# A change to a kernel

A Trainium2 kernel in raw Bass. Each change is traced through the code before it is run; then its result is given, and at the end why.

## The inputs

From the reference program:

~~~python
kernel_name = 'mk_flamingo_gated_d1_seqx_r4_d77ec5'
~~~

The reference program's inputs, by name, type and shape:

~~~text
x: float32 [4, 512, 512]
itok_BxS_13_99985: int32 [4, 512]
ctx_2048: float32 [4, 512, 512]
g_xattn: float32 [1]
g_ffn: float32 [1]
L0_ffn_w_gate: float32 [2048, 512]
L0_ffn_w_up: float32 [2048, 512]
L0_ffn_w_down: float32 [512, 2048]
~~~

## The kernel

This version passes the check below. Parts that the changes do not touch are left out, as marked.

~~~python
from contextlib import ExitStack
import concourse.bass as bass
from concourse import mybir
F32 = mybir.dt.float32
F32R = mybir.dt.float32r
BF16 = mybir.dt.bfloat16
I32 = mybir.dt.int32
I8 = mybir.dt.int8
ALU = mybir.AluOpType
ACT = mybir.ActivationFunctionType
AX_X = mybir.AxisListType.X
P = 128
T = 2048
D = 512
F = 2048
E = 4
NT = T // P
DC = D // P
FC = F // P
NQ = F // 512
VOCAB = 25000
# ... lines 22 to 28 stand in the diff
MAGIC = 12582912.0
HAD_SCALE = float(F) ** -0.5
C_TRI, C_SUM, C_RANK = 0, P // 2, P
C_IOTA, C_ID, C_H, C_ONE = P, 2 * P, 3 * P, 4 * P
C_TOK, C_ROW = 5 * P, 5 * P + NT
C_PART, C_N = 5 * P + 2 * NT, 5 * P + 2 * NT + 4
# ... lines 35 to 37 left out
class Steps:
    def __init__(self, eng, sem, base=0):
        self.eng, self.sem, self.base, self.n = eng, sem, base, 0
    def did(self, ins):
        ins.then_inc(self.sem, 1)
        self.n += 1
        return self.n
    def wait(self, number=None):
        self.eng.wait_ge(self.sem, self.base + (self.n if number is None else number))
def gated_moe_bitnet_kernel(nc, x, ids, ctxt, wgate, wup, wdown, gates, consts, out):
    with ExitStack() as persistent:
        def sb(name, shape, dt, stack=persistent):
            return stack.enter_context(nc.sbuf_tensor(name, shape, dt))
        def sem(name):
            return persistent.enter_context(nc.semaphore(name))
        cst = sb("cst", [P, C_N], F32)
        ident = cst[:, C_ID:C_ID + P]
        had = cst[:, C_H:C_H + P]
# ... lines 56 to 89 left out
        stage = sb("stage", [P, 4, 4 * D], F32, early)
# ... lines 91 to 124 left out
        weight = sb("weight", [P, NI], F32, early)
        tile_tab = sb("tile_tab", [P, NI], I32, early)
        exp_tab = sb("exp_tab", [P, NI], I32, early)
# ... lines 128 to 134 stand in the diff
        late = ExitStack()
        xqT = sb("xqT", [P, 2, DC, P], BF16, late)
        sg = sb("sg", [P, 2, 512], F32, late)
# ... lines 138 to 145 stand in the diff
        yq = sb("yq", [P, 2, F], BF16, late)
        y8 = sb("y8", [P, 2, 512], I8, late)
        yqT = sb("yqT", [P, NQ, 4, P], BF16, late)
        ymax_part = sb("ymax_part", [P, 2, 4], F32, late)
        ymax = sb("ymax", [P, 2], F32, late)
        yamax = sb("yamax", [P, 2], F32, late)
        yrec = sb("yrec", [P, 2], F32, late)
        yqs = sb("yqs", [P, 2], F32, late)
        out_s = sb("out_s", [P, NT], F32, late)
        res = sb("res", [P, 2, D], F32, late)
        late.close()
        bank = [persistent.enter_context(nc.psum_tensor(f"bank{b}", [P, 512], F32)) for b in range(8)]
        ps_xT, ps_h, ps_aT, ps_y, ps_rank, ps_order, ps_wsum = (bank[b] for b in (0, 1, 2, 3, 4, 5, 6))
        ps_y_last = bank[4]
        ps_gate, ps_up, ps_mT, ps_had, ps_down = bank[0], (bank[1], bank[2]), (bank[3], bank[5]), bank[4], (bank[6], bank[7])
        end_had = (ps_had, ps_up[0])
# ... lines 162 to 179 left out
        wscale_set, wround_set, wq_set = sem("wscale_set"), sem("wround_set"), sem("wq_set")
        fstats_set, frstd_set, xq_set = sem("fstats_set"), sem("frstd_set"), sem("xq_set")
        xamax_set, factors_set, xn2_set, xqs_set, xround_set = map(
            sem, ("xamax_set", "factors_set", "xn2_set", "xqs_set", "xround_set"))
        factor_c_set = sem("factor_c_set")
        pick_tile_set, row_picks_set = sem("pick_tile_set"), sem("row_picks_set")
        xrec_set, yamax_set, yrec_set = map(sem, ("xrec_set", "yamax_set", "yrec_set"))
        xqT_set = sem("xqT_set")
        gate_done, up_done, sg_set, prod_set = sem("gate_done"), sem("up_done"), sem("sg_set"), sem("prod_set")
        mixed_set, mT_done, mT_set = sem("mixed_set"), sem("mT_done"), sem("mT_set")
        had_done, y_set = sem("had_done"), sem("y_set")
# ... lines 191 to 197 stand in the diff
        res_free = sem("res_free")
        block = persistent.enter_context(nc.Block())
        W_DRAM = (wgate, wup, wdown)
        @block.sync
        def _(sp):
            sp.dma_start(idt[:, :], ids).then_inc(in_ids, 16)
            sp.dma_start(cst[:, 0:C_RANK], consts[:, 0:C_RANK]).then_inc(in_rank, 16)
            sp.dma_start(cst[:, C_RANK:C_N], consts[:, C_RANK:C_N]).then_inc(in_small, 16)
            sp.dma_start(gate_in[:, :], gates).then_inc(in_gate, 16)
            for e in range(E):
                if e == E - 1:
                    sp.wait_ge(gathered[1], 16)
                sp.dma_start(stage[:, e, :], ctxt[:, e, :]).then_inc(in_slot[e], 16)
            for w in range(3):
                for c in range(4):
                    if w == 0:
                        sp.wait_ge(ct_lo_set, c + 1)
                        sp.wait_ge(h_done, FIRST)
                    else:
                        sp.wait_ge(wround_set, 4 * (w - 1) + c + 1)
                    sp.dma_start(stage[:, c, :], W_DRAM[w][:, c, :]).then_inc(in_slot[c], 16)
# ... lines 219 to 226 stand in the diff
            def turn_y(t, m):
                if t == NT - 2:
                    sp.wait_ge((yq_end_set, yq_end_act)[m // 2], m % 2 + 1)
                else:
                    sp.wait_ge(yq_set, t * NQ + (m + 1))
                if t >= 1:
                    sp.wait_ge(down_done, (t - 1) * NQ + (m + 1))
                sp.dma_start_transpose(yqT[:, m, :, :], yq[:, t % 2, 512 * m:512 * (m + 1)]).then_inc(yqT_set[m], 16)
# ... lines 235 to 249 left out
        def _(pool):
# ... lines 251 to 255 left out
            def gather(t):
                pool.indirect_dma_start(out=xs[:, t, :], out_offset=None, in_=x,
                                        in_offset=bass.IndirectOffsetOnAxis(ap=order[:, t:t + 1], axis=0),
                                        bounds_check=T - 1).then_inc(gathered[min(t, 6)], 16)
            def item_scale(k, n):
                b = k % 2
                pool.wait_ge(stats_set, k + 1)
                nc.gpsimd.tensor_scalar(item_var[:, b:b + 1], item_mv[:, b, 1:2], 1.0, LN_EPS, ALU.mult,
                                        ALU.add).then_inc(pool_step, 1)
                pool.wait_ge(pool_step, n + 1)
                nc.gpsimd.tensor_tensor(item_rstd[:, b:b + 1], item_var[:, b:b + 1], neg_half[:, :],
                                        ALU.pow).then_inc(rstd_set, 1)
                return n + 1
            for t in range(3):
# ... lines 270 to 285 stand in the diff
                pool.wait_ge(fstats_set, t + 1)
                nc.gpsimd.tensor_scalar(ffn_var[:, b:b + 1], ffn_mv[:, b, 1:2], 1.0, LN_EPS, ALU.mult,
                                        ALU.add).then_inc(pool_step, 1)
                pool.wait_ge(pool_step, n + 1)
                nc.gpsimd.tensor_tensor(ffn_rstd[:, b:b + 1], ffn_var[:, b:b + 1], neg_half[:, :],
                                        ALU.pow).then_inc(pool_step, 1)
                pool.wait_ge(pool_step, n + 2)
                nc.gpsimd.tensor_scalar(ffn_shift[:, b:b + 1], ffn_mv[:, b, 0:1], ffn_rstd[:, b:b + 1], -1.0,
                                        ALU.mult, ALU.mult).then_inc(frstd_set, 1)
                return n + 2
# ... lines 296 to 307 left out
            def ffn_factors(t):
                b = t % 2
                pool.wait_ge(xamax_set, t + 1)
                if t >= 2:
                    pool.wait_ge(sg_set, NQ * (t - 1))
                nc.gpsimd.tensor_scalar(gate_s[:, b:b + 1], xamax[:, b:b + 1], gate_c[:, :], 1.0, ALU.mult, ALU.mult)
                nc.gpsimd.tensor_scalar(up_s[:, t:t + 1], xamax[:, b:b + 1], up_c[:, :], 1.0, ALU.mult,
                                        ALU.mult).then_inc(factors_set, 1)
            def half_sum(t):
                b = t % 2
                pool.wait_ge(mixed_set, t + 1)
                pool.dma_start(mixed[:, b, 0, :, :], mixed[:, b, 2, :, :], accum_op=ALU.add).then_inc(sum_done, 16)
            for k in range(5, NI):
# ... lines 321 to 334 stand in the diff
                    pool.wait_ge(res_set, r + 1)
                    pool.indirect_dma_start(out=out, in_=res[:, r % 2, :], in_offset=None,
                                            out_offset=bass.IndirectOffsetOnAxis(ap=order[:, r:r + 1], axis=0),
                                            bounds_check=T - 1).then_inc(stored[r % 2], 16)
                    if r >= 1:
                        pool.wait_ge(stored[(r - 1) % 2], 16 * ((r - 1) // 2 + 1))
# ... lines 341 to 347 stand in the diff
        @block.tensor
        def _(pe):
            def f32_transposes(bank_, src, done):
                for c in range(4):
                    last = nc.tensor.transpose(bank_[:, c * P:(c + 1) * P], src(c), ident)
                last.then_inc(done, 1)
# ... lines 354 to 361 left out
            for half in range(2):
                pe.wait_ge(picks_set, 2 + half)
                for t in range(NT // 2 * half, NT // 2 * (half + 1)):
                    last = nc.tensor.matmul(ps_wsum[:, 0:2 * NT], pick_row[:, t, :],
# ... lines 366 to 376 left out
            def product(bank_, lhs_hi, lhs_lo, e, done):
                last = None
# ... lines 379 to 462 left out
            def gate_up(t, b, n):
# ... lines 464 to 468 left out
                for c in range(DC):
                    last = nc.tensor.matmul(ps_gate[:, :], xqT[:, b, c, :],
# ... lines 471 to 475 left out
                for c in range(DC):
                    last = nc.tensor.matmul(ps_up[n % 2][:, :], xqT[:, b, c, :],
# ... lines 478 to 480 left out
            def mix_transposes(t, b, n):
                if n == 0:
                    pe.wait_ge(mixed_set, t + 1)
                if n == 2:
                    pe.wait_ge(sum_done, t * 16 + 16)
                f32_transposes(ps_mT[n % 2], lambda c: mixed[:, b, 1 - n // 2, 4 * (n % 2) + c, :], mT_done)
            def hadamard(t, n, bank_):
                pe.wait_ge(mT_set, t * NQ + n + 1)
                for c in range(4):
                    last = nc.tensor.matmul(bank_[:, c * P:(c + 1) * P], mT[:, n % 2, c, :], had, start=True, stop=True)
                last.then_inc(had_done, 1)
            def down_product_int(t, b, m):
                pe.wait_ge(yqT_set[m], t * 16 + 16)
                for g in range(4):
                    block_ = (m + 2) % NQ * 4 + g
                    last = nc.tensor.matmul(ps_down[b][:, :], yqT[:, m, g, :], wq[:, 2, block_ * D:(block_ + 1) * D],
                                            start=(m == 0 and g == 0), stop=(m == 3 and g == 3))
                last.then_inc(down_done, 1)
            def body(t, b, gu=True, had_=True, down=True, down_last=True):
# ... lines 500 to 511 stand in the diff
                            pe.wait_ge(y_set, q)
                        hadamard(t - 2, n, ps_had)
                    if y_quarter:
# ... lines 515 to 535 stand in the diff
                    if n >= 2:
                        pe.wait_ge(mT_set, B * NQ + n - 1)
                    mix_transposes(B, B % 2, n)
                def had_b(n):
                    pe.wait_ge(y_set, B * NQ + n - 1)
                    hadamard(B, n, end_had[n % 2])
# ... lines 542 to 547 left out
                mix(2)
                mix(3)
# ... lines 550 to 569 stand in the diff
                down_product_int(B, B % 2, 0)
                down_product_int(B, B % 2, 1)
                y_transposes(0)
                y_transposes(1)
                down_product_int(B, B % 2, 2)
                y_transposes(2)
                down_product_int(B, B % 2, 3)
                y_transposes(3)
                for m in range(NQ):
                    pe.wait_ge((yT_dve_set, yT_act_set)[m % 2], m // 2 + 1)
                    for g in range(4):
                        block_ = (m + 2) % NQ * 4 + g
                        last = nc.tensor.matmul(ps_down_last[:, :], yT_end[:, m, g, :],
                                                wq[:, 2, block_ * D:(block_ + 1) * D],
# ... lines 584 to 589 stand in the diff
                    last = nc.tensor.matmul(ps_yT[m][:, g * P:(g + 1) * P], yq[:, (NT - 1) % 2, cols], ident_bf[:, :],
                                            start=True, stop=True)
                last.then_inc(yT_done, 1)
            for t in range(1, 4):
                if t == 3:
                    pe.wait_ge(wq_set, 12)
                body(t, t % 2, had_=t >= 2, down=t >= 3, down_last=False)
# ... lines 597 to 604 left out
        def _(act_e):
# ... lines 606 to 610 left out
            nc.scalar.activation(pick_part[:, :, 1, :], pick_tile[:, :, :], ACT.Copy,
                                 scale=cst[:, C_PART:C_PART + 1]).then_inc(row_picks_set, 1)
# ... lines 613 to 620 left out
            def silu_h(k):
                act_e.wait_ge(h_done, k + 1)
                nc.scalar.activation(sil, (first_h[k] if k < FIRST else ps_h)[:, :], ACT.Silu).then_inc(sil_set, 1)
            def a_upper(k):
                act_e.wait_ge(aT_done, k + 1)
                nc.scalar.activation(aT_hi[:, :], ps_aT[:, :], ACT.Copy).then_inc(aT_hi_set, 1)
            def weight_abs(w, c):
                act_e.wait_ge(in_slot[c], w * 16 + 32)
                if w == 2:
                    act_e.wait_ge(wq_set, 4 + c + 1)
                nc.scalar.activation(wq[:, 2, c * F:(c + 1) * F], stage[:, c, :], ACT.Abs,
                                     accum_out=wabs[:, c:c + 1]).then_inc(wabs_set, 1)
# ... lines 633 to 639 stand in the diff
                ct_upper(e)
            x_upper(0, 0)
# ... lines 642 to 645 left out
            def ln_normalise(t, b):
                act_e.wait_ge(frstd_set, t + 1)
                nc.scalar.activation(xn2[:, b, :], xs[:, ds(t), :].rearrange("p a n -> p (a n)"), ACT.Identity,
                                     scale=ffn_rstd[:, b:b + 1], bias=ffn_shift[:, b:b + 1]).then_inc(xn2_set, 1)
            def ln_round(t, b):
                act_e.wait_ge(xqs_set, t + 1)
                nc.scalar.activation(xn2[:, b, :], xn2[:, b, :], ACT.Copy, bias=MAGIC,
                                     scale=xqs[:, b:b + 1]).then_inc(xround_set, 1)
            def first_silu(n):
# ... lines 655 to 659 left out
                nc.scalar.activation(sg[:, n % 2, :], first_gate[n % 2][:, :], ACT.Silu,
                                     scale=gate_s[:, 0:1]).then_inc(sg_set, 1)
            for k in range(1, NI):
# ... lines 663 to 685 left out
                if k == 13:
                    ln_round(0, 0)
                    ln_normalise(1, 1)
                if k == NI - 3:
                    first_silu(1)
# ... lines 691 to 696 stand in the diff
                    act_e.wait_ge(yq_set, q - 1)
                nc.scalar.activation(y8[:, m % 2, :], y[:, b, 512 * m:512 * (m + 1)], ACT.Copy,
                                     scale=yqs[:, b:b + 1]).then_inc(yround_set, 1)
            def y_widen(t, b, m):
                act_e.wait_ge(yround_set, t * NQ + m + 1)
                nc.scalar.activation(yq[:, b, 512 * m:512 * (m + 1)], y8[:, m % 2, :], ACT.Copy).then_inc(yq_set, 1)
            def mT_evacuate(t, n):
                q = t * NQ + n
                act_e.wait_ge(mT_done, q + 1)
                if not (isinstance(q, int) and q < 2):
                    act_e.wait_ge(had_done, q - 1)
                nc.scalar.activation(mT[:, n % 2, :, :].rearrange("p c m -> p (c m)"), ps_mT[n % 2][:, :],
                                     ACT.Copy).then_inc(mT_set, 1)
            def y_evacuate(t, b, n, bank_):
                act_e.wait_ge(had_done, t * NQ + n + 1)
                nc.scalar.activation(y[:, b, 512 * n:512 * (n + 1)], bank_[:, :], ACT.Copy).then_inc(y_set, 1)
            def body(t, b, gu=True, had_=True, rnd=True, rnd_last=True, xt=True):
                for n in range(NQ):
                    rounding, t_rnd, b_rnd = (rnd, t - 3, 1 - b) if n >= 1 else (rnd_last, t - 4, b)
                    m = (n - 1) % NQ
                    if had_:
                        mT_evacuate(t - 2, n)
                    if rounding and n != 1:
                        y_round(t_rnd, b_rnd, m)
                    if gu:
                        q = t * NQ + n
                        act_e.wait_ge(gate_done, q + 1)
                        if not (isinstance(q, int) and q < 2):
                            act_e.wait_ge(prod_set, q - 1)
                        if n == 0:
                            act_e.wait_ge(factors_set, t + 1)
                        nc.scalar.activation(sg[:, n % 2, :], ps_gate[:, :], ACT.Silu,
                                             scale=gate_s[:, b:b + 1]).then_inc(sg_set, 1)
                    if rounding and n == 1:
                        act_e.wait_ge(yqs_set, t_rnd + 1)
# ... lines 732 to 748 stand in the diff
                    act_e.wait_ge(yqs_set, t + 1)
                if i < 2:
                    act_e.wait_ge(yq_set, (NT - 2) * NQ)
                else:
                    act_e.wait_ge(yq_end_act, i - 1)
                nc.scalar.activation(y8[:, i % 2, :], y[:, b, 512 * m:512 * (m + 1)], ACT.Copy,
                                     scale=yqs[:, b:b + 1]).then_inc(yround_set, 1)
                act_e.wait_ge(yround_set, (NT - 2) * NQ + i + 1)
                act_e.wait_ge(yqT_set[m], t * 16 - 16)
                nc.scalar.activation(yq[:, b, 512 * m:512 * (m + 1)], y8[:, i % 2, :],
                                     ACT.Copy).then_inc(yq_end_act, 1)
            def drain():
                Z, A, B, C = NT - 4, NT - 3, NT - 2, NT - 1
# ... lines 762 to 764 left out
                mT_evacuate(B, 0)
                mT_evacuate(B, 1)
                integers(Z, 3)
                y_evacuate(B, B % 2, 0, end_had[0])
                y_evacuate(B, B % 2, 1, end_had[1])
                act_e.wait_ge(yqs_set, A + 1)
                integers(A, 0)
                mT_evacuate(B, 2)
                mT_evacuate(B, 3)
# ... lines 774 to 804 stand in the diff
                    body(t + b, b)
# ... lines 806 to 813 stand in the diff
            tt, ts, stt = nc.vector.tensor_tensor, nc.vector.tensor_scalar, nc.vector.scalar_tensor_tensor
            st = Steps(dve, dve_step)
# ... lines 816 to 820 left out
            st.wait()
            st.did(ts(member[:, 0, :], member[:, 1, :], -1.0, 1.0, ALU.mult, ALU.add))
            for e in range(1, E - 1):
                last = tt(member[:, e, :], member[:, e, :], member[:, e + 1, :], ALU.subtract)
            last.then_inc(member_set, 1)
            def ct_lower(e):
                dve.wait_ge(ct_hi_set, e + 1)
                hi = ct_hi[:, e * DC:(e + 1) * DC, :].rearrange("p c n -> p (c n)")
                lo = ct_lo[:, e * DC:(e + 1) * DC, :].rearrange("p c n -> p (c n)")
                tt(lo, stage[:, e, :], hi.bitcast(F32), ALU.subtract).then_inc(ct_lo_set, 1)
# ... lines 831 to 947 left out
            ct_lower(0)
            ct_lower(1)
# ... lines 950 to 954 left out
            dve.wait_ge(gathered[3], 16)
            stats(3, 1, st)
# ... lines 957 to 964 stand in the diff
                s.did(nc.vector.bn_stats(ffn_stats[:, b, :], rows(t)))
            def ln_aggregate(t, b, s):
                s.wait()
                nc.vector.memset(spacer[:, :], 0.0)
                nc.vector.bn_aggr(ffn_mv[:, b, :], ffn_stats[:, b, :]).then_inc(fstats_set, 1)
            def ln_max(t, b, s):
                dve.wait_ge(xn2_set, t + 1)
                return s.did(nc.vector.tensor_reduce(xmax[:, b:b + 1], xn2[:, b, :], AX_X, ALU.max,
                                                     apply_absolute_value=True))
            def ln_clip(b, s, max_step):
                s.wait(max_step)
                ts(xamax[:, b:b + 1], xmax[:, b:b + 1], Q_EPS, None, ALU.max).then_inc(xamax_set, 1)
            def ln_reciprocal(t, b):
                dve.wait_ge(xamax_set, t + 1)
                nc.vector.reciprocal(xrec[:, b:b + 1], xamax[:, b:b + 1]).then_inc(xrec_set, 1)
            def ln_quantise(t, b):
                dve.wait_ge(xround_set, t + 1)
                if not (isinstance(t, int) and t < 2):
                    dve.wait_ge(xqT_set, t * 16 - 16)
                ts(xq[:, b, :], xn2[:, b, :], MAGIC, QB - 1, ALU.subtract, ALU.min).then_inc(xq_set, 1)
            def weight_scale(w):
                own = slice(w, w + 1)
                dve.wait_ge(wsum_done, w + 1)
                st.did(nc.vector.tensor_reduce(wsum[:, own], ps_wsum[:, 0:4], AX_X, ALU.add))
                st.wait()
                st.did(ts(wmean[:, own], wsum[:, own], 1.0 / (D * F), Q_EPS, ALU.mult, ALU.max))
                st.wait()
                nc.vector.reciprocal(wscale[:, own], wmean[:, own]).then_inc(wscale_set, 1)
# ... lines 993 to 998 stand in the diff
                ln_clip(b, st, step)
                ln_reciprocal(t, b)
                dve.wait_ge(xrec_set, t + 1)
                ts(xqs[:, b:b + 1], xrec[:, b:b + 1], QB, 1.0, ALU.mult, ALU.mult).then_inc(xqs_set, 1)
            def multiply(t, b, n):
                dve.wait_ge(sg_set, t * NQ + (n + 1))
                dve.wait_ge(up_done, t * NQ + (n + 1))
# ... lines 1006 to 1011 stand in the diff
                src = (prod[:, b, :, :], bfly[:, :, :], prod[:, b, :, :])[n]
                src = src.rearrange("p (g two h) m -> p g two (h m)", two=2, h=2 ** n)
                if n == 2:
                    dst = mixed[:, b, 0:3:2, :, :].rearrange("p g (two h) m -> p g two (h m)", two=2)
                else:
                    dst = (bfly[:, :, :], prod[:, b, :, :])[n]
                    dst = dst.rearrange("p (g two h) m -> p g two (h m)", two=2, h=2 ** n)
                return tt(dst[:, :, half], src[:, :, 0], src[:, :, 1], ALU.subtract if half else ALU.add)
            for k in range(2, NI):
# ... lines 1021 to 1026 left out
                if k + 1 < NI:
# ... lines 1028 to 1032 left out
                if k == 13:
                    ln_scale_first(0, 0)
                if k == NI - 4:
# ... lines 1036 to 1045 stand in the diff
                update(k - 1, tau=tau_update)
                if more:
                    dve.wait_ge(item_done, k)
                    normalise(k + 2, b, tau_next)
                if k == 14:
                    ln_quantise(0, 0)
                if k == NI - 3:
                    multiply(0, 0, 0)
                a_lower(k)
                if k in (10, 11):
                    dve.wait_ge(item_done, k)
                    ln_stats(k - 10, k - 10, st)
                    ln_aggregate(k - 10, k - 10, st)
# ... lines 1059 to 1067 stand in the diff
                    st.did(ts(gate_c[:, :], wmean[:, 0:1], 1.0 / QB, None, ALU.mult))
                    st.did(ts(up_c[:, :], wmean[:, 1:2], HAD_SCALE / QB, None, ALU.mult))
                    ts(down_c[:, :], wmean[:, 2:3], tanh_g[:, 1:2], 1.0 / QB, ALU.mult,
                       ALU.mult).then_inc(factor_c_set, 1)
# ... lines 1072 to 1085 stand in the diff
                dve.wait_ge(y_set, t * NQ + end)
                return s.did(nc.vector.tensor_reduce(ymax_part[:, b, part:part + 1], y[:, b, 512 * first:512 * end],
                                                     AX_X, ALU.max, apply_absolute_value=True))
            def y_max_all(b, s, part_step, parts=2):
                s.wait(part_step)
                return s.did(nc.vector.tensor_reduce(ymax[:, b:b + 1], ymax_part[:, b, 0:parts], AX_X, ALU.max))
            def y_clip(t, b, s, max_step):
                dve.wait_ge(factors_set, t + 1)
                s.wait(max_step)
# ... lines 1095 to 1098 left out
            def finish(t, b, bank_=None):
                dve.wait_ge(down_done, t * NQ + NQ)
                dve.wait_ge(res_free, t + 1)
                stt(res[:, b, :], (ps_down[b] if bank_ is None else bank_)[:, :], out_s[:, ds(t)], rows(t), ALU.mult, ALU.add).then_inc(res_set, 1)
            def body(t, b, s, gu=True, bf=True, ym=True, rnd=True, fin=True, ln=True, ln2=True):
                o = 1 - b
                for n in range(NQ):
                    if ln and n == 2:
                        ln_reciprocal(t + 1, o)
                    if ln and n == 3:
                        ln_quantise(t + 1, o)
                    if rnd and n == 0 and gu:
                        y_step = y_max(t - 3, o, 1, (2, 4), s)
                    if bf:
                        if n == 0:
                            dve.wait_ge(prod_set, (t - 1) * NQ + NQ)
                        else:
                            s.wait(bfly_step)
                        if n == 2 and not (isinstance(t, int) and t < 3):
                            dve.wait_ge(mT_done, (t - 3) * NQ + NQ)
                        if n < 3:
                            s.did(butterfly(o, n, 0))
                    if rnd and n == 0 and not gu:
                        y_step = y_max(t - 3, o, 1, (2, 4), s)
                    if rnd and n == 1:
                        y_reciprocal(t - 3, o)
                    if fin and n == 3:
                        finish(t - 4, b)
                    if bf:
                        if n == 3:
                            butterfly(o, n, 1).then_inc(mixed_set, 1)
                        else:
                            bfly_step = s.did(butterfly(o, n, 1))
                    if rnd and n == 0:
                        y_step = y_max_all(o, s, y_step)
                    if ln and n == 1:
                        max_step = ln_max(t + 1, o, s)
                    if ln2 and n == 3:
                        ln_stats(t + 2, b, s)
                    if ym and n == 2:
                        y_max(t - 2, b, 0, (0, 2), s)
                    if gu:
                        multiply(t, b, n)
                    if ln and n == 1:
                        ln_clip(o, s, max_step)
                    if ln2 and n == 3:
                        ln_aggregate(t + 2, b, s)
                    if rnd and n == 0:
                        y_clip(t - 3, o, s, y_step)
# ... lines 1148 to 1162 left out
            def drain():
                Z, A, B, C = NT - 4, NT - 3, NT - 2, NT - 1
                c = C % 2
                dve.wait_ge(prod_set, C * NQ + NQ)
                st.did(butterfly(c, 0, 0))
                step = y_max(A, A % 2, 1, (2, 4), st)
                level = st.did(butterfly(c, 0, 1))
                end_scales(A, step, 2)
                for n in (1, 2):
                    st.wait(level)
                    if n == 2:
# ... lines 1174 to 1183 stand in the diff
                dve.wait_ge(yqs_set, B + 1)
                for m in range(2):
                    y_integers(B, B % 2, m)
# ... lines 1187 to 1193 stand in the diff
                dve.wait_ge(yqs_set, C + 1)
                for m in (0, 2):
                    y_integers(C, c, m)
# ... lines 1197 to 1199 left out
                    nc.vector.tensor_copy(yT_end[:, m, :, :].rearrange("p g t -> p (g t)"),
                                          ps_yT[m][:, :]).then_inc(yT_dve_set, 1)
                finish(B, B % 2)
# ... lines 1203 to 1227 stand in the diff
            base, per = st.n, st.n - before
            with dve.Fori(2, NT // 2 - 1) as pair:
                for b in range(2):
                    t = pair * 2
                    s = Steps(dve, dve_step, (t + (b - 4)) * per + base)
                    body(t + b, b, s)
# ... lines 1234 to 1283 left out
~~~

## The check

Each version is built for the chip and then run in the instruction-level simulator with its race detector on. The run must end, and the outputs must be finite and agree with the reference within bounds. A version can fail by a data race, a semaphore race, a deadlock, NaN or inf, wrong values, a read of memory that it has not written, or a refusal by the build. The simulator fills memory that was never written with NaN and refuses most reads of bytes that still belong to an earlier tile.

## Change 1, to the kernel above

~~~diff
--- before.py
+++ after.py
@@ -22,7 +22,6 @@
 PER_EXPERT = VOCAB // E
 NI = NT + E - 1
 N_LEAD = 6
-LAST_ORDER = (0, 2, 1, 3)
 LN_EPS = 1e-5
 Q_EPS = 1e-5
 QB = 128.0
@@ -128,7 +127,7 @@
         xT_whole = [wq[:, 0, 2 * D * k:2 * D * (k + 1)].bitcast(F32) for k in range(FIRST)]
         def w8(w, c):
             if w == 2 and c == 3:
-                return stage[:, 1, F - F // 4:F].bitcast(I8)
+                return stage[:, 2, F // 2:F // 2 + F // 4].bitcast(I8)
             slot = c + 1 if w == 2 else c
             return wq[:, min(w + 1, 2), slot * F:slot * F + F // 2].bitcast(I8)
         early.close()
@@ -138,8 +137,7 @@
         prod = sb("prod", [P, 2, FC, P], F32, late)
         bfly = sb("bfly", [P, FC, P], F32, late)
         mixed = sb("mixed", [P, 2, 3, FC // 2, P], F32, late)
-        mT = sb("mT", [P, NQ, 4, P], F32, late)
-        neg_had = sb("neg_had", [P, P], F32, late)
+        mT = sb("mT", [P, 2, 4, P], F32, late)
         ident_bf = sb("ident_bf", [P, P], BF16, late)
         yT_end = sb("yT_end", [P, NQ, 4, P], BF16, late)
         y = sb("y", [P, 2, F], F32, late)
@@ -191,7 +189,7 @@
         yqs_set, yround_set, yq_set, yq_end_set = map(
             sem, ("yqs_set", "yround_set", "yq_set", "yq_end_set"))
         down_done, res_set, sum_done = sem("down_done"), sem("res_set"), sem("sum_done")
-        neg_had_set, yq_end_act = sem("neg_had_set"), sem("yq_end_act")
+        ident_set, yq_end_act, last_sum_set = sem("ident_set"), sem("yq_end_act"), sem("last_sum_set")
         yT_done, yT_dve_set, yT_act_set = sem("yT_done"), sem("yT_dve_set"), sem("yT_act_set")
         yqT_set = [sem(f"yqT_set{m}") for m in range(NQ)]
         stored = [sem("stored0"), sem("stored1")]
@@ -219,8 +217,8 @@
             sp.wait_ge(wround_set, 9)
             def turn_x(t):
                 sp.wait_ge(xq_set, t + 1)
-                if t == 1:
-                    sp.wait_ge(gate_done, 1)
+                if t >= 1:
+                    sp.wait_ge(gate_done, NQ * (t - 1) + 1)
                 if t >= 2:
                     sp.wait_ge(up_done, NQ * (t - 1))
                 sp.dma_start_transpose(xqT[:, t % 2, :, :], xq[:, t % 2, :]).then_inc(xqT_set, 16)
@@ -270,16 +268,14 @@
                 gather(t)
             n = item_scale(0, n)
             n = item_scale(1, n)
-            for t in range(3, 6):
+            for t in range(3, 7):
                 gather(t)
             n = item_scale(2, n)
-            for t in range(6, 10):
-                gather(t)
             n = item_scale(3, n)
-            for t in range(10, 14):
+            for t in range(7, 11):
                 gather(t)
             n = item_scale(4, n)
-            for t in range(14, NT):
+            for t in range(11, NT):
                 gather(t)
             def ffn_scale(t, n):
                 b = t % 2
@@ -321,14 +317,19 @@
                 n = item_scale(k, n)
                 if k in (12, 13):
                     n = ffn_scale(k - 12, n)
-            pool.wait_ge(factor_c_set, 1)
-            ffn_factors(0)
+                if k == NI - 3:
+                    pool.wait_ge(factor_c_set, 1)
+                    ffn_factors(0)
+                if k == NI - 2:
+                    ffn_factors(1)
+                    n = ffn_scale(2, n)
+            n = ffn_scale(3, n)
             for t in range(NT + 4):
                 if 3 <= t < NT:
                     y_int_scale(t - 3)
-                if t + 1 < NT:
+                if 1 <= t and t + 1 < NT:
                     ffn_factors(t + 1)
-                    if t >= 1:
+                    if t >= 3:
                         x_int_scale(t + 1)
                 if t >= 4:
                     r = t - 4
@@ -341,7 +342,7 @@
                         pool.nop().then_inc(res_free, 1)
                 if 1 <= t < NT:
                     half_sum(t - 1)
-                if t + 2 < NT:
+                if 2 <= t and t + 2 < NT:
                     n = ffn_scale(t + 2, n)
             pool.wait_ge(stored[0], 16 * (NT // 2))
             pool.wait_ge(stored[1], 16 * (NT // 2))
@@ -500,12 +501,15 @@
                 for n in range(NQ):
                     y_quarter, t_down, b_down = (down, t - 3, 1 - b) if n == 3 else (down_last, t - 4, b)
                     m = (n - 3) % NQ
-                    if had_:
+                    opening = isinstance(t, int) and t == 2 and n == 0
+                    if had_ and not opening:
                         mix_transposes(t - 2, b, n)
                     if gu:
                         if isinstance(t, int) and t == 1 and n == 1:
                             down_product(NI - 1)
                         gate_up(t, b, n)
+                    if opening:
+                        mix_transposes(t - 2, b, n)
                     if had_:
                         q = (t - 2) * NQ + n
                         if not (isinstance(q, int) and q == 0):
@@ -515,21 +519,11 @@
                         if m == 0 and not (isinstance(t, int) and t < 5):
                             pe.wait_ge(res_set, t - 4)
                         down_product_int(t_down, b_down, m)
-            def last_transposes(p):
-                if p == 0:
-                    pe.wait_ge(mixed_set, NT)
-                f32_transposes(ps_mT[p % 2], lambda c: mixed[:, (NT - 1) % 2, 2 * (p % 2), 4 * (p // 2) + c, :], mT_done)
-            def last_hadamard(p):
-                first = 2 * (p // 2)
-                upper, lower = (first + 2) % NQ, (first + 3) % NQ
-                pe.wait_ge(mT_set, (NT - 1) * NQ + first + 2)
-                if p == 0:
-                    pe.wait_ge(neg_had_set, 1)
-                for c in range(4):
-                    nc.tensor.matmul(end_had[p % 2][:, c * P:(c + 1) * P], mT[:, upper, c, :], had, start=True, stop=False)
-                    last = nc.tensor.matmul(end_had[p % 2][:, c * P:(c + 1) * P], mT[:, lower, c, :],
-                                            had if p % 2 else neg_had[:, :], start=False, stop=True)
-                last.then_inc(had_done, 1)
+            def last_transposes(n):
+                pe.wait_ge(mixed_set, NT)
+                if n == 2:
+                    pe.wait_ge(last_sum_set, 1)
+                f32_transposes(ps_mT[n % 2], lambda c: mixed[:, (NT - 1) % 2, 1 - n // 2, 4 * (n % 2) + c, :], mT_done)
             def drain():
                 Z, A, B, C = NT - 4, NT - 3, NT - 2, NT - 1
                 def mix(n):
@@ -550,20 +544,16 @@
                 down_product_int(Z, Z % 2, 3)
                 had_b(2)
                 had_b(3)
-                for p in range(2):
-                    pe.wait_ge(mT_set, B * NQ + p + 3)
-                    last_transposes(p)
                 pe.wait_ge(res_set, A - 1)
                 down_product_int(A, A % 2, 0)
-                pe.wait_ge(y_set, B * NQ + 3)
-                last_hadamard(0)
-                for p in range(2, 4):
-                    last_transposes(p)
-                pe.wait_ge(y_set, B * NQ + 4)
-                last_hadamard(1)
-                for p in range(2, 4):
-                    pe.wait_ge(y_set, C * NQ + p - 1)
-                    last_hadamard(p)
+                for n in range(2):
+                    pe.wait_ge(mT_set, B * NQ + n + 3)
+                    last_transposes(n)
+                for n in range(NQ):
+                    pe.wait_ge(y_set, B * NQ + n + 3)
+                    hadamard(C, n, end_had[n % 2])
+                    if n < 2:
+                        last_transposes(n + 2)
                 for m in range(1, NQ):
                     down_product_int(A, A % 2, m)
                 pe.wait_ge(res_set, B - 1)
@@ -584,6 +574,8 @@
                                                 start=(m == 0 and g == 0), stop=(m == 3 and g == 3))
                 last.then_inc(down_done, NQ)
             def y_transposes(m):
+                if m == 0:
+                    pe.wait_ge(ident_set, 1)
                 pe.wait_ge((yq_end_set, yq_end_act)[m % 2], 2 + m // 2 + 1)
                 for g in range(4):
                     cols = slice(512 * m + g * P, 512 * m + (g + 1) * P)
@@ -633,7 +625,7 @@
             def weight_round(w, c):
                 act_e.wait_ge(wscale_set, w + 1)
                 if w == 2 and c == 3:
-                    act_e.wait_ge(wround_set, 10)
+                    act_e.wait_ge(wround_set, 11)
                 nc.scalar.activation(w8(w, c), stage[:, c, :], ACT.Copy,
                                      scale=wscale[:, w:w + 1]).then_inc(wround_set, 1)
             for e in range(E - 1):
@@ -691,6 +683,7 @@
                     ln_round(1, 1)
                 if k == NI - 2:
                     first_silu(3)
+                    ln_normalise(2, 0)
             def y_round(t, b, m):
                 q = t * NQ + m
                 if not (isinstance(q, int) and q < 2):
@@ -732,17 +725,18 @@
                         y_round(t_rnd, b_rnd, m)
                     if rounding:
                         y_widen(t_rnd, b_rnd, m)
-                    if xt and n == 0:
+                    if isinstance(t, int) and t == 1:
+                        if n == 0:
+                            ln_round(2, 0)
+                            ln_normalise(3, 1)
+                        if n == 1:
+                            ln_round(3, 1)
+                    elif xt and n == 0:
                         ln_normalise(t + 1, 1 - b)
-                    if xt and n == 2:
+                    elif xt and n == 2:
                         ln_round(t + 1, 1 - b)
                     if had_:
                         y_evacuate(t - 2, b, n, ps_had)
-            def last_evacuate(p):
-                act_e.wait_ge(mT_done, (NT - 1) * NQ + p + 1)
-                act_e.wait_ge(had_done, (NT - 1) * NQ - 2 if p < 2 else (NT - 1) * NQ)
-                nc.scalar.activation(mT[:, (p + 2) % NQ, :, :].rearrange("p c m -> p (c m)"), ps_mT[p % 2][:, :],
-                                     ACT.Copy).then_inc(mT_set, 1)
             def end_integers(t, m, i):
                 b = t % 2
                 if i % 2 == 0:
@@ -774,31 +768,26 @@
                 integers(A, 1)
                 y_evacuate(B, B % 2, 2, end_had[0])
                 y_evacuate(B, B % 2, 3, end_had[1])
-                last_evacuate(0)
-                last_evacuate(1)
                 integers(A, 2)
+                mT_evacuate(C, 0)
+                mT_evacuate(C, 1)
                 integers(A, 3)
-                last_evacuate(2)
-                last_evacuate(3)
-                last_y(0)
-                last_y(1)
+                y_evacuate(C, C % 2, 0, end_had[0])
+                mT_evacuate(C, 2)
+                y_evacuate(C, C % 2, 1, end_had[1])
+                mT_evacuate(C, 3)
                 end_integers(B, 2, 0)
-                last_y(2)
+                y_evacuate(C, C % 2, 2, end_had[0])
                 end_integers(B, 3, 1)
-                last_y(3)
+                y_evacuate(C, C % 2, 3, end_had[1])
                 end_integers(C, 1, 2)
                 end_integers(C, 3, 3)
                 for m in (1, 3):
                     act_e.wait_ge(yT_done, m + 1)
                     nc.scalar.activation(yT_end[:, m, :, :].rearrange("p g t -> p (g t)"), ps_yT[m][:, :],
                                          ACT.Copy).then_inc(yT_act_set, 1)
-            def last_y(p):
-                n = LAST_ORDER[p]
-                act_e.wait_ge(had_done, (NT - 1) * NQ + p + 1)
-                nc.scalar.activation(y[:, (NT - 1) % 2, 512 * n:512 * (n + 1)], end_had[p % 2][:, :],
-                                     ACT.Copy).then_inc(y_set, 1)
             for t in range(1, 4):
-                body(t, t % 2, had_=t >= 2, rnd=t >= 3, rnd_last=False)
+                body(t, t % 2, had_=t >= 2, rnd=t >= 3, rnd_last=False, xt=t >= 3)
             with act_e.Fori(2, NT // 2 - 1) as pair:
                 for b in range(2):
                     t = pair * 2
@@ -806,8 +795,7 @@
             for t in range(NT - 2, NT):
                 body(t, t % 2, xt=t < NT - 1)
                 if t == NT - 2:
-                    nc.scalar.activation(ident_bf[:, :], ident, ACT.Copy)
-                    nc.scalar.activation(neg_had[:, :], had, ACT.Copy, scale=-1.0).then_inc(neg_had_set, 1)
+                    nc.scalar.activation(ident_bf[:, :], ident, ACT.Copy).then_inc(ident_set, 1)
             drain()
         @block.vector
         def _(dve):
@@ -957,8 +945,8 @@
             act_mul(1)
             x_lower(2, 0)
             ct_lower(2)
+            ct_lower(3)
             normalise(3, 1)
-            ct_lower(3)
             update(0)
             a_lower(1)
             def ln_stats(t, b, s):
@@ -993,6 +981,8 @@
             def weight_clip(w, c):
                 j = 4 * w + c
                 dve.wait_ge(wround_set, j + 1)
+                if w == 2 and c >= 1:
+                    dve.wait_ge(wq_set, j)
                 ts(wq[:, w, c * F:(c + 1) * F], w8(w, c), 1.0, -1.0, ALU.min, ALU.max).then_inc(wq_set, 1)
             def ln_scale_first(t, b):
                 step = ln_max(t, b, st)
@@ -1006,6 +996,15 @@
                 up = first_up if isinstance(t, int) and t == 0 else ps_up
                 tt(prod[:, b, 4 * n:4 * n + 4, :].rearrange("p c m -> p (c m)"), up[n % 2][:, :],
                    sg[:, n % 2, :], ALU.mult).then_inc(prod_set, 1)
+            def butterfly_part(b, n, half, part):
+                src, dst = ((prod[:, b, :, :], bfly[:, :, :]), (bfly[:, :, :], prod[:, b, :, :]))[n]
+                groups = FC // 2 ** (n + 2)
+                own = slice(groups * part, groups * (part + 1))
+                src, dst = (a.rearrange("p (g two h) m -> p g two (h m)", two=2, h=2 ** n)[:, own] for a in (src, dst))
+                return tt(dst[:, :, half], src[:, :, 0], src[:, :, 1], ALU.subtract if half else ALU.add)
+            def levels(n, part):
+                st.did(butterfly_part(0, n, 0, part))
+                return st.did(butterfly_part(0, n, 1, part))
             def butterfly(b, n, half):
                 if n == 3:
                     return tt(mixed[:, b, 1, :, :], mixed[:, b, 0, :, :], mixed[:, b, 2, :, :], ALU.subtract)
@@ -1036,10 +1035,12 @@
                     ln_scale_first(1, 1)
                 if k == NI - 2:
                     multiply(0, 0, 1)
+                    dve.wait_ge(prod_set, 2)
+                    level_a = levels(0, 0)
                 if k == NI - 1:
                     multiply(0, 0, 3)
                     dve.wait_ge(prod_set, NQ)
-                    level = st.did(butterfly(0, 0, 0))
+                    level_b = levels(0, 1)
                 dve.wait_ge(item_done, k - 1)
                 if more:
                     stats(k + 2, b, st, tau_next)
@@ -1059,9 +1060,14 @@
                 if k == NI - 4:
                     ln_stats(2, 0, st)
                     ln_aggregate(2, 0, st)
+                if k == NI - 3:
+                    ln_stats(3, 1, st)
+                    ln_aggregate(3, 1, st)
                 if k == NI - 2:
                     multiply(0, 0, 2)
                     ln_quantise(1, 1)
+                    st.wait(level_a)
+                    levels(1, 0)
                 if i == 3 and w < 3:
                     weight_scale(w)
                 if k == 14:
@@ -1072,14 +1078,9 @@
                 for j in range(8):
                     if k == (4, 5, 6, 7, 9, 10, 11, 12)[j]:
                         weight_clip(j // 4, j % 4)
-                for c in range(3):
-                    if k == (14, 16, 17)[c]:
+                for c in range(4):
+                    if k == (14, 16, 16, 17)[c]:
                         weight_clip(2, c)
-            level = st.did(butterfly(0, 0, 1))
-            weight_clip(2, 3)
-            st.wait(level)
-            st.did(butterfly(0, 1, 0))
-            level = st.did(butterfly(0, 1, 1))
             dve.wait_ge(item_done, NI - 1)
             def y_max(t, b, part, quarters, s):
                 first, end = quarters
@@ -1174,10 +1175,11 @@
                         dve.wait_ge(mT_done, A * NQ + NQ)
                     st.did(butterfly(c, n, 0))
                     last = butterfly(c, n, 1)
-                    if n == 1:
-                        level = st.did(last)
-                    else:
-                        last.then_inc(mixed_set, 1)
+                    level = st.did(last)
+                st.wait(level)
+                butterfly(c, 3, 1).then_inc(mixed_set, 1)
+                dve.wait_ge(mixed_set, NT)
+                tt(mixed[:, c, 0, :, :], mixed[:, c, 0, :, :], mixed[:, c, 2, :, :], ALU.add).then_inc(last_sum_set, 1)
                 y_max(B, B % 2, 0, (0, 2), st)
                 step = y_max(B, B % 2, 1, (2, 4), st)
                 end_scales(B, step, 2)
@@ -1187,7 +1189,7 @@
                 finish(Z, Z % 2)
                 for p in range(NQ):
                     dve.wait_ge(y_set, C * NQ + p + 1)
-                    n = LAST_ORDER[p]
+                    n = p
                     step = st.did(nc.vector.tensor_reduce(ymax_part[:, c, p:p + 1], y[:, c, 512 * n:512 * (n + 1)],
                                                           AX_X, ALU.max, apply_absolute_value=True))
                 end_scales(C, step, NQ)
@@ -1203,25 +1205,25 @@
                 finish(C, c, ps_down_last)
             def flags(t):
                 return dict(gu=t < NT, bf=1 <= t <= NT, ym=2 <= t < NT, rnd=3 <= t, fin=4 <= t,
-                            ln=1 <= t < NT - 1, ln2=t < NT - 2)
-            dve.wait_ge(wq_set, 12)
+                            ln=3 <= t < NT - 1, ln2=t < NT - 2)
+            ln_scale_first(2, 0)
             multiply(1, 1, 0)
+            st.wait(level_b)
+            level = levels(1, 1)
             update(NI - 1)
+            ln_quantise(2, 0)
             dve.wait_ge(item_done, NI)
             st.wait(level)
             st.did(butterfly(0, 2, 0))
             multiply(1, 1, 1)
             level = st.did(butterfly(0, 2, 1))
-            max_step = ln_max(2, 0, st)
-            ln_clip(0, st, max_step)
             multiply(1, 1, 2)
-            ln_reciprocal(2, 0)
             st.wait(level)
             butterfly(0, 3, 1).then_inc(mixed_set, 1)
-            ln_stats(3, 1, st)
+            dve.wait_ge(wq_set, 12)
             multiply(1, 1, 3)
-            ln_aggregate(3, 1, st)
-            ln_quantise(2, 0)
+            ln_scale_first(3, 1)
+            ln_quantise(3, 1)
             for t in range(2, 4):
                 before = st.n
                 body(t, t % 2, st, **flags(t))
~~~

### Trace

1. Hunks, in order.
 - `LAST_ORDER` goes. `w8(2,3)` moves from `stage[:,1]` to `stage[:,2]`.
 - `mT` shrinks to 2 slots and `neg_had` goes.
 - `neg_had_set` becomes `ident_set`, and `last_sum_set` is new.
 - SP: `turn_x(t)` waits `gate_done >= 4(t-1)+1` for every t >= 1.
 - Pool: gathers are regrouped. `ffn_factors(0)`, `ffn_factors(1)`, `ffn_scale(2)` and `ffn_scale(3)` come early; `x_int_scale` starts at t=4.
 - PE: at t=2, n=0 the mix transposes follow the gate. The last item uses the plain Hadamard path.
 - ACT: `weight_round(2,3)` waits 11; `ln_normalise(2,0)` is at k=17. Body 1 gets `ln_round(2,0)`, `ln_normalise(3,1)` and `ln_round(3,1)`. The drain is rewritten.
 - DVE: butterflies of item 0 are split in parts, clips are regrouped, and stats of item 3 come at k=16. The opening after the loop is reordered, with `ln_scale_first(2,0)` first and `ln_scale_first(3,1)` last. The drain adds a last sum.

2. `w8(2,3)`: `stage[:, 2, F//2:F//2 + F//4]` is 512 fp32, or 2048 int8, the right size. If `stage` is the first early tile, it starts at byte 16384+4096=20480. In the late layout xqT takes 2048 bytes and sg 4096, so prod spans 6144 to 22528 and the new bytes are `prod[:,1]` quarter 3. `dve.wait_ge(wq_set, 12)` stands before `multiply(1, 1, 3)`. The source slot 2 was read by `weight_round(2,2)`, whose end `wround_set >= 11` marks. This closes.

3. Split butterflies. For n=0, groups = 16//4 = 4, so part 0 covers blocks 0-7. For n=1, groups = 2 of four blocks each, again 0-7. `dve.wait_ge(prod_set, 2)` covers the two written quarters, and `st.wait(level_a)` precedes `levels(1, 0)`. `level_b` guards `levels(1, 1)`, and `st.wait(level)` guards `butterfly(0, 2, 0)`. The values are complete. Under the same layout assumption, `bfly` blocks 0-7 lie over stage slots 2 and 3. Whether `weight_round(2,3)` precedes `first_silu(1)` on ACT is in left-out lines, so that reuse stays undecided.

4. Pool opening. At k=16 `factor_c_set` and `xamax_set >= 1` are waited for; the visible DVE producer of `xamax_set` 1 is at k=13. At k=17 `ffn_factors(1)` needs `xamax_set` 2 (DVE k=15), and `ffn_scale(2)` needs `fstats_set` 3 (DVE k=15). After the loop `ffn_scale(3)` needs `fstats_set` 4 (DVE k=16). No cycle shows there. `ffn_mv[:,1]` is rewritten at k=16 after `ln_scale_first(1,1)` waited for `xn2_set` 2, which follows the pool's `frstd_set` 2. That closes the reuse.

5. `turn_x`: turn 2 needs `gate_done >= 5`, the first gate of item 1, which needs `xqT_set` from turn 1 only. Turn 3 needs 9, the first gate of item 2, which needs turn 2. No self-dependence appears.

6. ACT body 1 against the DVE opening. Does `ln_round(3, 1)` ask for something DVE gives only later? `ln_round(t, b)` begins with `act_e.wait_ge(xqs_set, t + 1)`, so t=3 needs `xqs_set >= 4`. ACT order in `body(1, 1)`:
 - n=0: the Silu for `sg`, giving `sg_set` = 4+1 = 5, then `ln_round(2, 0)` (`xqs_set >= 3`) and `ln_normalise(3, 1)`.
 - n=1: Silu, `sg_set` = 6, then `ln_round(3, 1)`, `xqs_set >= 4`.
 - n=2: Silu, `sg_set` = 7.
 - n=3: Silu, `sg_set` = 8.

 `t` is a Python int from `for t in range(1, 4)`, so the branch `isinstance(t, int) and t == 1` is taken.

7. The DVE side. `xqs_set` gets 1 and 2 from `ln_scale_first(0,0)` and `(1,1)`, and 3 from `ln_scale_first(2, 0)` right after the loop. The remaining order is `multiply(1,1,0)`, ..., `ln_quantise(2, 0)`, ..., `multiply(1,1,1)`, `butterfly(0,2,1)`, `multiply(1,1,2)`, `butterfly(0,3,1)`, the wait for `wq_set`, `multiply(1,1,3)`, `ln_scale_first(3, 1)`. `multiply` begins with `dve.wait_ge(sg_set, t * NQ + (n + 1))`:
 - `multiply(1,1,0)` needs 5, available.
 - `multiply(1,1,1)` needs 6, available: ACT issues that Silu before `ln_round(3, 1)`.
 - `multiply(1,1,2)` needs 7. ACT makes 7 only at n=2, after `ln_round(3, 1)`.

 ACT therefore waits for `xqs_set` 4 while DVE stands two multiplies short of producing it.

8. Can another increment fill `xqs_set` to 4? The body of `x_int_scale` is left out, but its call is now under `if t >= 3`, so its first call is `x_int_scale(4)` at pool step 3. Pool step 2 runs `ffn_factors(3)` first, with `pool.wait_ge(xamax_set, t + 1)` = 4, and that increment sits in `ln_clip` inside the same `ln_scale_first(3, 1)`. It also needs `sg_set >= 8`. The pool is thus blocked behind the same point. Can another increment fill `sg_set` to 7? Item 0 supplies four through `first_silu`, and the visible body increments are the two counted. The base of four agrees with `multiply(1,1,0)` needing 5. No way out of the circle appears.

9. Does the cycle depend on timing? Both waits sit in fixed program order on the two queues, and the Trainium skill's "TensorE: Matmul & The Clock Gate" page is needed only for ACT and DVE queues being strict FIFO, which it states. No later Silu can overtake the blocked `ln_round`. The old order ran `ln_round(2, 0)` at n=2 of body 1, after that quarter's Silu, against a DVE chain that ran `ln_reciprocal(2, 0)` after `multiply(1,1,2)`, so it had no such circle.

10. Remaining places, briefly. `mT` with two slots: `mT_evacuate` waits `had_done >= q - 1`, the reader two quarters back. The last sum adds `mixed[0]` and `mixed[2]` after the wait on `mixed_set` NT, and PE waits `last_sum_set` before n=2, whose index is `1 - n // 2` = 0. Quarters 0 and 1 read index 1, written by `butterfly(c, 3, 1)`. `ident_bf` is guarded by `ident_set` before `y_transposes(0)`. These hold and come after the stall.

11. Weighing. The only other open item is the ordering of `bfly` over stage slot 3, which hidden lines decide. The circle of steps 6 to 8 is certain on every schedule: ACT at `xqs_set >= 4`, DVE at `sg_set >= 7`, each behind the other, with Pool and PE starving after them. The forecast is a deadlock during item 1, before any output row is stored.

Verdict before the run: it deadlocks (chance of passing: 3 in 100).

### Result

The version deadlocked.

~~~text
DeadlockException: Deadlock detected!
simulate(): machine quiescent with 22 timeline(s) still parked — deadlock:
  Core 0: DVE waits for ACT, ACT waits for PL, PL waits for DVE.
  The program has branches, so an instruction said to be still to come may never run.
  Core 0: DVE is stuck at I-6044 (EventSemaphore, just before kernel.py:997): sg_set (Sem164) is 6 and must be >= 7. ACT I-4617 (Activation, kernel.py:721) would add 1, but c
~~~

## Trying a fix

Steps 6 to 8 found it: DVE I-6044, at `sg_set` 6 of 7, is `multiply(1, 1, 2)`; ACT I-4617 would add the seventh but stays behind `ln_round(3, 1)`. The message is cut there. The round must follow the fourth Silu, since `ln_scale_first(3, 1)` follows `multiply(1, 1, 3)`.

~~~diff
--- before.py
+++ after.py
@@ -730,5 +730,5 @@
                             ln_round(2, 0)
                             ln_normalise(3, 1)
-                        if n == 1:
+                        if n == 3:
                             ln_round(3, 1)
                     elif xt and n == 0:
~~~

At n=3 the Silu has already raised `sg_set` to 8, so both remaining multiplies run and `ln_scale_first(3, 1)` raises `xqs_set` to 4. `ln_normalise(3, 1)` still comes first, and `ln_quantise(3, 1)` only needs the later round. No count changes. The remaining risk is what the stall hid: the handover to `body(2)`, the loop's step counts and the rewritten drain. Their printed waits close, but some lines are left out. Chance of passing: 77 in 100.

The patched version passed the check.

The run confirms the patch: it cures the circle, though it was not run on a chip. It gives up only the placement of item 3's round between Silus 2 and 3 of body 1. "must follow the fourth Silu" holds only while DVE's order is kept: `ln_scale_first(3, 1)` could move before `multiply(1, 1, 2)` instead, an order that was not run. "`ln_quantise(3, 1)` only needs the later round" is false: it also waits for `xqT_set` 32.

## Why change 1 failed

The rule comes from the code plus a skill page: a wait never passes if every increment that could complete its count lies, on in-order queues, behind instructions that themselves wait, directly or through other engines, for something behind this wait.

Before the change, body 1 rounded item 2, at n=2, after that quarter's Silu, and DVE ran `ln_reciprocal(2, 0)` after `multiply(1, 1, 2)`, which needed no later Silu. Item 3 was rounded in body 2.

A chip would hang too: the Trainium skill's "TensorE: Matmul & The Clock Gate" page gives ScalarE and VectorE strict FIFO queues.

The trace in hindsight. The forecast was right. Steps 6 and 7 decided it, and their counts hold against the code.

Step 8 is false in placing the Pool's block: "Pool step 2 runs `ffn_factors(3)` first ... The pool is thus blocked behind the same point". The Pool never reaches t=2. At t=1 `ffn_factors(2)` passes with `xamax_set` 3 and `sg_set` 4, then `half_sum(0)` waits for `mixed_set` 1, which comes from `butterfly(0, 3, 1)`, behind DVE's blocked `multiply(1, 1, 2)`. That is the message's "PL waits for DVE". Its "ACT waits for PL" fits `xqs_set`, which `x_int_scale(4)` would also have to raise, since no printed line raises it for items after 3; the body of `x_int_scale` is left out, so this link is inferred. The conclusion, no help from the Pool, stands. Step 1 also misstates the end of the DVE opening: `ln_quantise(3, 1)`, not `ln_scale_first(3, 1)`, is its last call before the loop over t; the circle does not depend on this.

Step 2 and the `bfly` placement in step 3 rested on left-out allocations. As for the `bfly` doubt of step 3, the patched version keeps that layout and passed.

To carry over. When a change moves a wait or an increment on an in-order queue, list the order of every engine involved and follow each wait to the increment that fills it. If that increment stands behind another wait, follow that one too, and check that the chain never comes back to something behind the first wait.
